# A change to a kernel

A Trainium2 kernel in Tile for eight cores. Each change is traced through the code before it is run; then its result is given, and at the end why.

## The inputs

From the reference program:

~~~python
kernel_name = 'mk_vit_tower_cls_d1_tok_img1024_r4_0a2d14'
~~~

The reference program's inputs, by name, type and shape, before any split over the cores:

~~~text
x: bfloat16 [64, 3, 96, 96]
cls_tok: bfloat16 [1, 1, 256]
L0_tok_W: bfloat16 [256, 768]
L0_tok_b: bfloat16 [256]
L0_attn_W_key: bfloat16 [256, 256]
L0_attn_W_query: bfloat16 [256, 256]
L0_attn_W_value: bfloat16 [256, 256]
L0_attn_W_proj: bfloat16 [256, 256]
L0_ffn_weight: bfloat16 [256, 256]
L0_ffn_bias: bfloat16 [256]
~~~

## The kernel

This version passes the check below.

~~~python
import ml_dtypes
import numpy as np
from concourse import bass_isa
import concourse.tile as tile
from concourse import mybir
from concourse import replica_groups as rg
F32 = mybir.dt.float32
BF16 = mybir.dt.bfloat16
OP = mybir.AluOpType
ACT = mybir.ActivationFunctionType
AX = mybir.AxisListType
REDMAX = bass_isa.ReduceOp.max
GROUPS = [list(range(8))]
T = 37
NT = 8 * T
H = NT // 2
U = 99
def input_shard_spec():
    return {"x": (("core_a", "core_b", "hbm"), None, None, None)}
def _consts():
    import jax.numpy as jnp
    d = 128
    w = jnp.power(10000.0 * jnp.ones(d, dtype=jnp.float32), 2.0 * jnp.arange(d, dtype=jnp.float32) / d)
    pos = np.asarray(jnp.stack([jnp.sin(w), jnp.cos(w)], axis=1).reshape(-1), dtype=np.float32)
    pos = np.concatenate([pos - pos.mean(), pos.mean(keepdims=True)])
    hi = pos.astype(ml_dtypes.bfloat16)
    lo = (pos - hi.astype(np.float32)).astype(ml_dtypes.bfloat16)
    cls = (np.arange(NT) % T) == 0
    ind = np.stack([~cls / 256.0, cls / 256.0, ~cls * 1.0, ~cls * 1.0]).astype(ml_dtypes.bfloat16)
    return np.stack([hi, lo]), ind
def _peer(arm):
    me = arm.logical
    root = rg.logical_to_physical_core_id(me - me % 8, arm.node_id_4)
    peer = rg.CoreAddress.from_physical(root)
    mask = rg.get_dma_mask_from_physical(arm.pa.phys, root)
    return peer.pnc, peer.rid, mask
def kernel(tc: tile.TileContext, ins: dict, outs: list) -> None:
    nc = tc.nc
    cpos, cind = _consts()
    cdram = (nc.inline_tensor(cpos, name="kpos"), nc.inline_tensor(cind, name="kind"))
    with tc.sbuf_pool(name="sb", bufs=1) as sb, tc.psum_pool(name="ps", bufs=1) as pool:
        n = [0]
        def ps(shape, dt, name, bank):
            n[0] += 1
            return pool.tile(shape, dt, name=f"{name}_{n[0]}", tag=f"{name}_{n[0]}", offset=2048 * bank)
        every = sb.tile([128, 32], F32, name="every")
        G = sb.tile([U, 7, 3, 256], BF16, name="G")
        every2 = sb.tile([128, 24], F32, name="every2")
        G2 = sb.tile([U, 8, 768], BF16, name="G2")
        with tc.collective(replica_groups=GROUPS, shared_outs=[every[:], G[:], every2[:], G2[:]], sems=6) as cc:
            with tc.manual_schedule():
                _main(tc, nc, ins, outs[0], cdram, sb, ps, every, G, every2, G2, cc)
def _main(tc, nc, ins, out, cdram, sb, ps, every, G, every2, G2, cc):
    v, s, g, pe, sy = nc.vector, nc.scalar, nc.gpsimd, nc.tensor, nc.sync
    x = ins["x"]
    W = sb.tile([128, 2, 768], BF16, name="W")
    xs = sb.tile([96, 3, 768], BF16, name="xs")
    def load_x(eng, c):
        eng.dma_start(out=xs[:, c, :], in_=x[:, c, :, :].rearrange("n h w -> n (h w)").rearrange("n (k f) -> n k f", f=768))
    wn = {}
    def load_w(eng, name):
        t = sb.tile([128, 2, 256], BF16, name="n_" + name)
        eng.dma_start(out=t[:], in_=ins[name][:, :].rearrange("(h p) c -> p h c", p=128))
        wn[name] = t
    s.preload_act_table_set("natural_log_exp_and_others")
    sy.dma_start(out=W[:], in_=ins["L0_tok_W"][:, :].rearrange("(h p) d -> p h d", p=128))
    load_x(s, 0)
    load_x(sy, 1)
    load_x(s, 2)
    load_w(sy, "L0_attn_W_key")
    ind = sb.tile([4, NT], BF16, name="ind")
    crow = sb.tile([4, 257], BF16, name="crow")
    s.dma_start(out=crow[2:4], in_=cdram[0][:, :])
    s.dma_start(out=ind[:], in_=cdram[1][:, :])
    load_w(s, "L0_attn_W_query")
    load_w(sy, "L0_attn_W_value")
    load_w(sy, "L0_attn_W_proj")
    load_w(sy, "L0_ffn_weight")
    warm = sb.tile([128, 512], BF16, name="warm")
    v.memset(warm[:], 0.0)
    identf = sb.tile([128, 128], F32, name="identf")
    v.memset(identf[:], 0.0)
    rb = sb.tile([2, 256], BF16, name="rb")
    fb = sb.tile([1, 256], BF16, name="fb")
    g.dma_start(out=rb[0:1], in_=ins["L0_tok_b"][:].rearrange("(o c) -> o c", o=1))
    g.dma_start(out=rb[1:2], in_=ins["cls_tok"][0, :, :])
    g.affine_select(out=identf[:], in_=identf[:], pattern=[[1, 128]], compare_op=OP.not_equal, fill=1.0, base=0, channel_multiplier=-1)
    g.dma_start(out=fb[:], in_=ins["L0_ffn_bias"][:].rearrange("(o c) -> o c", o=1))
    pwarm = ps([128, 512], F32, "pwarm", 7)
    for _ in range(7):
        pe.matmul(pwarm[:], warm[:, 0:128], warm[:], start=True, stop=True)
    cmat = sb.tile([128, 2, 256], BF16, name="cmat")
    v.memset(cmat[:], -1.0 / 256.0)
    ones = sb.tile([128, 128], BF16, name="ones")
    v.memset(ones[:], 1.0 / 256.0)
    ident = sb.tile([128, 128], BF16, name="ident")
    v.tensor_copy(out=ident[:], in_=identf[:])
    for kt in range(2):
        v.tensor_scalar(out=cmat[:, kt, kt * 128 : kt * 128 + 128], in0=identf[:], scalar1=-1.0 / 256.0, scalar2=None, op0=OP.add)
    par = sb.tile([128, 2], F32, name="par")
    for r in range(2):
        v.tensor_reduce(out=par[:, r : r + 1], in_=identf[:].rearrange("p (h r d) -> p r h d", r=2, d=16)[:, r], axis=AX.XY, op=OP.add)
    ones1 = sb.tile([1, 128], BF16, name="ones1")
    epsc = sb.tile([128, 1], F32, name="epsc")
    sel = sb.tile([64, 2, 64], BF16, name="sel")
    mrow = sb.tile([64, 8, T], BF16, name="mrow")
    onesblk = sb.tile([128, 32], BF16, name="onesblk")
    vblk = sb.tile([128, 8, 8, 32], BF16, name="vblk")
    dT = sb.tile([128, 2, 300], BF16, name="dT")
    sq = sb.tile([128, 2, NT], BF16, name="sq")
    xn = [sb.tile([128, 2, H + 27], BF16, name=f"xn{i}") for i in range(2)]
    km = [sb.tile([128, 2, 4, 2, 64], BF16, name=f"km{i}") for i in range(2)]
    qT = [sb.tile([128, 2, H], BF16, name=f"qT{i}") for i in range(2)]
    OT = sb.tile([128, 300, 2], BF16, name="OT")
    mean = sb.tile([1, 300], BF16, name="mean")
    xq = sb.tile([128, 3, 2, 100], BF16, name="xq")
    am = sb.tile([128, 4], F32, name="am")
    wa0 = sb.tile([128, 1], F32, name="wa0")
    wa = sb.tile([128, 4], F32, name="wa")
    g.memset(epsc[:], 1e-5)
    g.memset(ones1[:], 1.0)
    g.memset(mrow[:], 0.0)
    g.affine_select(out=mrow[:], in_=mrow[:], pattern=[[0, 8], [1, T]], compare_op=OP.is_ge, fill=-1e30, base=0, channel_multiplier=-1)
    def pool_rest():
        g.partition_all_reduce(wa[:, 0:1], wa0[:], channels=128, reduce_op=REDMAX)
        for r in range(2):
            g.tensor_copy(out=sel[:, r, :], in_=identf[0:64, 0:64])
        for i in range(2):
            g.memset(xn[i][:, :, H:], 0.0)
            g.memset(km[i][:].rearrange("p h n r k -> p (h n r) k")[:, :, T:64], 0.0)
        g.memset(dT[:, :, NT:], 0.0)
        g.memset(OT[:, NT:], 0.0)
        g.memset(mean[:, NT:], 0.0)
        g.memset(am[:], 1e-12)
        g.memset(onesblk[:], 0.0)
        g.memset(onesblk[0:64, 0:16], 256.0)
        g.memset(onesblk[64:128, 16:32], 256.0)
        g.memset(vblk[:], 0.0)
    xr = sb.tile([96, 3, 6, 128], BF16, name="xr")
    xT = sb.tile([128, 3, 6, 96], BF16, name="xT")
    wT = sb.tile([128, 6, 256], BF16, name="wT")
    Wv = W[:].rearrange("p h (a k c) -> p h c a k", a=2, c=3)
    def copy(eng, dst, src):
        eng.copy(out=dst, in_=src) if eng is s else eng.tensor_copy(out=dst, in_=src)
    def reorder(c):
        v.tensor_copy(
            out=xr[:, c].rearrange("p w (h q) -> p w h q", h=8),
            in_=xs[:, c, :].rearrange("p (h w q) -> p w h q", h=8, w=6),
        )
    def xprep(c, eng):
        px = ps([128, 6, 96], BF16, "px", 4 + c)
        for w in range(6):
            pe.transpose(out=px[:, w, :], in_=xr[:, c, w], identity=ident[0:96, 0:96])
        copy(eng, xT[:, c], px[:])
    wpm = sb.tile([128, 8], BF16, name="wpm")
    nm = sb.tile([128, 6], F32, name="nm")
    def wmeans():
        p = ps([128, 6], F32, "pcw", 0)
        for q in range(6):
            for kt in range(2):
                pe.matmul(p[:, q : q + 1], Wv[:, kt, q // 2, q % 2, :], ones[:, 0:1], start=(kt == 0), stop=(kt == 1))
        return p
    pws = {}
    def wprep(c):
        pw = ps([128, 2, 256], BF16, "pw", 1 + c)
        for a in range(2):
            for kt in range(2):
                pe.transpose(out=pw[:, a, kt * 128 : kt * 128 + 128], in_=Wv[:, kt, c, a, :], identity=ident[:])
        pws[c] = pw
    def wcopy(c):
        for a in range(2):
            q = 2 * c + a
            s.activation(out=wT[:, q, :], in_=pws[c][:, a], func=ACT.Identity, bias=nm[:, q : q + 1])
    def tpose(t, name, bank):
        p = ps([128, 2, 256], BF16, "p_" + name, bank)
        for kt in range(2):
            for hf in range(2):
                pe.transpose(out=p[:, kt, hf * 128 : hf * 128 + 128], in_=t[:, hf, kt * 128 : kt * 128 + 128], identity=ident[:])
        return p
    def wtile(name):
        return sb.tile([128, 2, 256], BF16, name="t_" + name)
    def scale_of(a):
        v.reciprocal(out=a[:, 1:2], in_=a[:, 0:1])
        v.tensor_scalar(out=a[:, 2:3], in0=a[:, 1:2], scalar1=448.0 * 2**20, scalar2=448.0 * 2**20, op0=OP.mult, op1=OP.min)
    wkT, wqT, wvT, wfT, wpc = wtile("wk"), wtile("wq"), wtile("wv"), wtile("wf"), wtile("wpc")
    wn_f = wn["L0_ffn_weight"]
    msum = sb.tile([2, 1], F32, name="msum")
    def patch(c, dst, lhs, start):
        for a in range(2):
            q = 2 * c + a
            rhs = xT[:, c].rearrange("p w (nh a) -> p a nh w", a=2)[:, a]
            for d, l in zip(dst, lhs(q)):
                pe.matmul(d, l, rhs, start=(start and q == 0), stop=False, skip_group_check=True)
    def inner(p):
        return p.rearrange("p (n t) -> p n t", t=T)[:, :, 1:T]
    pcw = wmeans()
    reorder(0)
    wprep(0)
    v.tensor_scalar(out=nm[:], in0=pcw[:], scalar1=-1.0, scalar2=None, op0=OP.mult)
    v.tensor_copy(out=wpm[:, 2:8], in_=pcw[:])
    wcopy(0)
    reorder(1)
    reorder(2)
    xprep(0, v)
    wprep(1)
    wcopy(1)
    xprep(1, v)
    wprep(2)
    wcopy(2)
    v.tensor_reduce(out=msum[:], in_=rb[:], axis=AX.X, op=OP.add)
    xprep(2, v)
    v.tensor_scalar(out=crow[0:2, 0:256], in0=rb[:], scalar1=256.0, scalar2=msum[:], op0=OP.mult, op1=OP.subtract)
    v.tensor_copy(out=crow[0:2, 256:257], in_=msum[:])
    pd = ps([128, 2, 512], F32, "pd", 0)
    pdv = [inner(pd[:, hf, 0:NT]) for hf in range(2)]
    def patch_d(c):
        patch(c, pdv, lambda q: [wT[:, q, hf * 128 : hf * 128 + 128] for hf in range(2)], True)
    def rows(dst, lhs):
        pe.matmul(inner(dst[:, 0:NT]), lhs, inner(ind[:]), start=False, stop=True, skip_group_check=True)
        pe.matmul(dst[:, 0:NT:T], lhs, ind[:, 0:NT:T], start=True, stop=True, skip_group_check=True)
    for c in range(3):
        patch_d(c)
    for hf in range(2):
        rows(pd[:, hf], crow[:, hf * 128 : hf * 128 + 128])
    v.tensor_reduce(out=wa0[:], in_=wn_f[:], axis=AX.XY, op=OP.max, apply_absolute_value=True)
    wp = wn["L0_attn_W_proj"]
    pfb = ps([128, 260], F32, "pfb", 7)
    pe.matmul(pfb[0:U, 0:256], ones1[:, 0:U], fb[:], start=True, stop=True)
    fbb = sb.tile([U, 256], F32, name="fbb")
    pwk = tpose(wn["L0_attn_W_key"], "wk", 4)
    pwq = tpose(wn["L0_attn_W_query"], "wq", 5)
    for kt in range(2):
        for hf in range(2):
            pe.matmul(pfb[:, 256 + kt : 257 + kt], wp[:, hf, kt * 128 : kt * 128 + 128], ones[:, 0:1], start=(hf == 0), stop=(hf == 1))
    pool_rest()
    cut = (slice(0, H), slice(H, NT))
    rs = sb.tile([128, NT], F32, name="rs")
    pvar = [ps([128, H + 8], F32, "pvar", 2 + i) for i in range(2)]
    for i, c in enumerate(cut):
        s.activation(out=sq[:, :, c], in_=pd[:, :, c], func=ACT.Square)
        for kt in range(2):
            pe.matmul(pvar[i][:, 0:H], ones[:], sq[:, kt, c], start=(kt == 0), stop=(kt == 1))
    copy(s, fbb[:], pfb[0:U, 0:256])
    copy(s, wpm[:, 0:2], pfb[:, 256:258])
    for i, c in enumerate(cut):
        s.activation(out=rs[:, c], in_=pvar[i][:, 0:H], func=ACT.Ln, bias=epsc[:])
        s.activation(out=rs[:, c], in_=rs[:, c], func=ACT.Exp, scale=-0.5)
    copy(v, wkT[:], pwk[:])
    v.tensor_copy(out=dT[:, :, 0:NT], in_=pd[:, :, 0:NT])
    copy(v, wqT[:], pwq[:])
    def normal(i):
        c = cut[i]
        v.tensor_tensor(out=xn[i][:, :, 0:H], in0=dT[:, :, c], in1=rs[:, c].rearrange("p (o c) -> p o c", o=1).to_broadcast([128, 2, H]), op=OP.mult)
    def qk(w, i, name, bank):
        p = ps([128, 2, H], F32, name, bank)
        for hf in range(2):
            for kt in range(2):
                pe.matmul(p[:, hf, :], w[:, kt, hf * 128 : hf * 128 + 128], xn[i][:, kt, 0:H], start=(kt == 0), stop=(kt == 1))
        return p
    def kevac(p, i, r, eng):
        src = p[:].rearrange("p h (n t) -> p h n t", t=T)
        dst = km[i][:, :, :, r, 0:T]
        m = par[:, r : r + 1]
        if eng is s:
            s.activation(out=dst, in_=src, func=ACT.Copy, scale=m)
        else:
            v.tensor_scalar(out=dst, in0=src, scalar1=m, scalar2=None, op0=OP.mult)
    def qevac(p, i):
        v.tensor_copy(out=qT[i][:], in_=p[:])
    pv = {}
    def vmat(i, b0, b1):
        for r, b in enumerate((b0, b1)):
            pv[i, r] = ps([128, 4, 128], F32, "pv", b)
        for n in range(4):
            for kt in range(2):
                for r in range(2):
                    pe.matmul(pv[i, r][64 * r : 64 * r + 64, n, :], xn[i][:, kt, n * T : n * T + 64], wvT[:, kt].rearrange("p (h r d) -> p r h d", r=2, d=16)[:, r], start=(kt == 0), stop=(kt == 1))
    def vevac(i, r, eng):
        rows = slice(64 * r, 64 * r + 64)
        dst = vblk[rows, 4 * i : 4 * i + 4, :, 16 * r : 16 * r + 16].rearrange("p n h d -> p (n h) d")
        copy(eng, dst, pv[i, r][rows].rearrange("p n (h d) -> p (n h) d", d=16))
    E = [[sb.tile([128, 4, 2, 2, T], BF16, name=f"E{i}{b}") for b in range(2)] for i in range(2)]
    rec = sb.tile([128, 2, 4, 2, T], F32, name="rec")
    pS, pD, pO = {}, {}, {}
    span = sb.tile([128, 8], F32, name="span")
    def masks(i, b, bank):
        pS[i, b] = ps([128, 2, 512], F32, "pS", bank)
        for j in range(2):
            pe.matmul(pS[i, b][:, j, 0:NT], sel[:].rearrange("p a k -> p (a k)"), mrow[:].rearrange("p a q -> p (a q)"), start=True, stop=False, skip_group_check=True)
    def scores(i, b):
        for n in range(4):
            for hf in range(2):
                for j in range(2):
                    r = slice(32 * (2 * b + j), 32 * (2 * b + j) + 32)
                    pe.matmul(
                        pS[i, b][:, j, (n * 2 + hf) * T : (n * 2 + hf) * T + T],
                        km[i][r, hf, n].rearrange("p r k -> p (r k)"), qT[i][r, hf, n * T : n * T + T],
                        start=False, stop=True, skip_group_check=True,
                    )
    def exps(i, b):
        s.activation(
            out=E[i][b][:].rearrange("p n j h q -> p j n (h q)"),
            in_=pS[i, b][:, :, 0:NT].rearrange("p j (n c) -> p j n c", n=4), func=ACT.Exp, scale=1.0 / 1024.0,
            accum_out=span[:, 2 * i + b : 2 * i + b + 1],
        )
    def denominators(i):
        for j in range(4):
            pe.matmul(pD[i][32 * j : 32 * j + 32, 0:NT], onesblk[:], E[i][j // 2][:, :, j % 2].rearrange("p n h q -> p n (h q)"), start=True, stop=True)
    def values(i):
        for n in range(4):
            for hf in range(2):
                for j in range(4):
                    pe.matmul(
                        pO[i][32 * j : 32 * j + 32, (n * 2 + hf) * T : (n * 2 + hf) * T + T],
                        vblk[:, 4 * i + n, 4 * hf + j, :], E[i][j // 2][:, n, j % 2, hf, :], start=True, stop=True,
                    )
    def rlog(i):
        s.activation(out=rec[:, i].rearrange("p n h q -> p (n h q)"), in_=pD[i][:, 0:NT], func=ACT.Ln)
    def rexp(i):
        r = rec[:, i].rearrange("p n h q -> p (n h q)")
        s.activation(out=r, in_=r, func=ACT.Exp, scale=-1.0, accum_out=span[:, 4 + i : 5 + i])
    def normalise(i):
        v.tensor_tensor(
            out=OT[:, i * H : i * H + H, :].rearrange("p (n q) h -> p n h q", q=T),
            in0=pO[i][:, 0:NT].rearrange("p (n h q) -> p n h q", n=4, h=2), in1=rec[:, i], op=OP.mult,
        )
    R4, GRID = 1.0 + 2.0**-20, 1.5 * 2**14
    wq8 = sb.tile([128, 2, 256], BF16, name="wq8")
    wb = sb.tile([128, 2, 256], F32, name="wb")
    wr = sb.tile([128, 2, 256], F32, name="wr")
    masks(0, 0, 6)
    pc = ps([128, 2, 256], F32, "pc", 1)
    for kt in range(2):
        for hf in range(2):
            pe.matmul(pc[:, kt, :], wp[:, hf, kt * 128 : kt * 128 + 128], cmat[:, hf, :], start=(hf == 0), stop=(hf == 1))
    copy(s, wpc[:], pc[:])
    pwv = tpose(wn["L0_attn_W_value"], "wv", 0)
    normal(0)
    normal(1)
    copy(v, wvT[:], pwv[:])
    pkA = qk(wkT, 0, "pk", 2)
    pqA = qk(wqT, 0, "pq", 3)
    pkB = qk(wkT, 1, "pk", 0)
    pqB = qk(wqT, 1, "pq", 1)
    kevac(pkA, 0, 0, s)
    kevac(pkA, 0, 1, s)
    qevac(pqA, 0)
    masks(0, 1, 4)
    scores(0, 0)
    scores(0, 1)
    kevac(pkB, 1, 0, v)
    kevac(pkB, 1, 1, v)
    qevac(pqB, 1)
    masks(1, 0, 2)
    v.tensor_scalar(out=wa[:, 0:1], in0=wa[:, 0:1], scalar1=1e-12, scalar2=None, op0=OP.max)
    scale_of(wa)
    exps(0, 0)
    exps(0, 1)
    scores(1, 0)
    exps(1, 0)
    masks(1, 1, 6)
    scores(1, 1)
    exps(1, 1)
    vmat(0, 0, 1)
    vmat(1, 4, 5)
    pD[0] = ps([128, 512], F32, "pD", 2)
    denominators(0)
    vevac(0, 0, v)
    vevac(0, 1, s)
    rlog(0)
    pD[1] = ps([128, 512], F32, "pD", 6)
    denominators(1)
    vevac(1, 0, v)
    vevac(1, 1, v)
    rlog(1)
    rexp(0)
    rexp(1)
    pO[0] = ps([128, 512], F32, "pO", 3)
    values(0)
    tok = [slice(u * U, u * U + U) for u in range(3)]
    pd2 = [ps([U, 512], F32, "pd2", u) for u in (0, 1)]
    for u in range(2):
        for kt in range(2):
            pe.matmul(pd2[u][:, 0:256], dT[:, kt, tok[u]], cmat[:, kt, :], start=(kt == 0), stop=False)
    pwf = tpose(wn_f, "wf", 2)
    pO[1] = ps([128, 512], F32, "pO", 7)
    values(1)
    pd2.append(ps([U, 512], F32, "pd2", 4))
    for kt in range(2):
        pe.matmul(pd2[2][:, 0:256], dT[:, kt, tok[2]], cmat[:, kt, :], start=(kt == 0), stop=False)
    v.tensor_reduce(out=span[:, 6:7], in_=span[:, 0:6], axis=AX.X, op=OP.add)
    v.tensor_scalar(out=am[:, 3:4], in0=span[:, 6:7], scalar1=1e26, scalar2=0.5, op0=OP.is_lt, op1=OP.is_lt)
    normalise(0)
    normalise(1)
    s.activation(out=wb[:], in_=pwf[:], func=ACT.Copy, scale=wa[:, 2:3])
    v.scalar_tensor_tensor(out=wr[:], in0=wb[:], scalar=R4, in1=wb[:], op0=OP.mult, op1=OP.subtract)
    ssq = sb.tile([U, 3], F32, name="ssq")
    junk = sb.tile([U, 256], BF16, name="junk")
    def project(u):
        for kt in range(2):
            pe.matmul(pd2[u][:, 0:256], OT[:, tok[u], kt], wpc[:, kt, :], start=False, stop=(kt == 1))
    def square(u):
        s.activation(out=junk[:], in_=pd2[u][:, 0:256], func=ACT.Square, accum_out=ssq[:, u : u + 1])
    def peak(u):
        v.tensor_reduce(out=am[0:U, u : u + 1], in_=pd2[u][:, 0:256], axis=AX.X, op=OP.max, apply_absolute_value=True)
    project(0)
    square(0)
    peak(0)
    project(1)
    project(2)
    square(1)
    peak(2)
    square(2)
    peak(1)
    v.reciprocal(out=wa[:, 3:4], in_=wa[:, 2:3])
    v.tensor_scalar(out=wq8[:], in0=wr[:], scalar1=GRID, scalar2=GRID, op0=OP.add, op1=OP.subtract)
    r2 = sb.tile([U, 3], F32, name="r2")
    s.activation(out=r2[:], in_=ssq[:], func=ACT.Ln, scale=1.0 / 256.0, bias=epsc[0:U])
    s.activation(out=r2[:], in_=r2[:], func=ACT.Exp, scale=-0.5)
    v.tensor_tensor(out=am[0:U, 0:3], in0=am[0:U, 0:3], in1=r2[:], op=OP.mult)
    mine = sb.tile([128, 4], F32, name="mine")
    g.partition_all_reduce(mine[:], am[:], channels=128, reduce_op=REDMAX)
    inc = cc.remote_dma_broadcast_einops(every[:], mine[:], remote_sem=cc.sems[0], repeat="R p f -> S p (R f)")
    cc.wait_inc(cc.sems[0], inc, acquire=[every[:]])
    xh = sb.tile([U, 3, 256], BF16, name="xh")
    pxh = ps([128, 2, 512], BF16, "pxh", 3)
    pm = ps([1, 512], F32, "pm", 5)
    for c in range(3):
        patch(c, [inner(pm[:, 0:NT])], lambda q: [wpm[:, 2 + q : 3 + q]], True)
    rows(pm, crow[:, 256:257])
    copy(v, mean[:, 0:NT], pm[:, 0:NT])
    pmc = ps([U, 4], F32, "pmc", 6)
    mc = sb.tile([U, 4], F32, name="mc")
    for u in range(3):
        s.activation(out=xh[:, u], in_=pd2[u][:, 0:256], func=ACT.Copy, scale=r2[:, u : u + 1])
        for hf in range(2):
            pe.transpose(out=pxh[:, hf, u * 100 : u * 100 + U], in_=xh[:, u, hf * 128 : hf * 128 + 128], identity=ident[0:U, 0:U])
        if u == 0:
            for t in range(3):
                pe.matmul(pmc[:, t : t + 1], mean[:, tok[t]], ones1[:, 0:1], start=True, stop=False)
                for kt in range(2):
                    pe.matmul(pmc[:, t : t + 1], OT[:, tok[t], kt], wpm[:, kt : kt + 1], start=False, stop=(kt == 1))
    copy(s, mc[:, 0:3], pmc[:, 0:3])
    v.tensor_scalar(out=wa[:, 3:4], in0=wa[:, 3:4], scalar1=2.0**40, scalar2=None, op0=OP.mult)
    hb = [sb.tile([U, 256], F32, name=f"hb{u}") for u in range(3)]
    def residual(u):
        v.scalar_tensor_tensor(out=hb[u][:], in0=pd2[u][:, 0:256], scalar=mc[:, u : u + 1], in1=fbb[:], op0=OP.add, op1=OP.add)
    residual(0)
    residual(2)
    xa = sb.tile([128, 4], F32, name="xa")
    v.tensor_reduce(out=xa[:, 0:1], in_=every[:].rearrange("p (r f) -> p r f", f=4)[:, :, 0:3], axis=AX.XY, op=OP.max)
    scale_of(xa)
    residual(1)
    v.reciprocal(out=xa[:, 3:4], in_=xa[:, 2:3])
    qb = sb.tile([128, 3, 2, 100], F32, name="qb")
    qr = sb.tile([128, 3, 2, 100], F32, name="qr")
    deq = sb.tile([128, 1], F32, name="deq")
    ob = sb.tile([U, 3, 256], BF16, name="ob")
    pF = []
    for u in range(3):
        s.activation(out=qb[:, u, :, 0:U], in_=pxh[:, :, u * 100 : u * 100 + U], func=ACT.Copy, scale=xa[:, 2:3])
    for u in range(3):
        v.scalar_tensor_tensor(out=qr[:, u, :, 0:U], in0=qb[:, u, :, 0:U], scalar=R4, in1=qb[:, u, :, 0:U], op0=OP.mult, op1=OP.subtract)
        v.tensor_scalar(out=xq[:, u, :, 0:U], in0=qr[:, u, :, 0:U], scalar1=GRID, scalar2=GRID, op0=OP.add, op1=OP.subtract)
        if u == 0:
            v.tensor_tensor(out=deq[:], in0=xa[:, 3:4], in1=wa[:, 3:4], op=OP.mult)
        pF.append(ps([U, 256], F32, "pF", (2, 5, 7)[u]))
        for kt in range(2):
            pe.matmul(pF[u][:], xq[:, u, kt, 0:U], wq8[:, kt, :], start=(kt == 0), stop=(kt == 1))
        if u:
            v.scalar_tensor_tensor(out=ob[:, u - 1], in0=pF[u - 1][:], scalar=deq[0:U], in1=hb[u - 1][:], op0=OP.mult, op1=OP.add)
    v.scalar_tensor_tensor(out=ob[:, 2], in0=pF[2][:], scalar=deq[0:U], in1=hb[2][:], op0=OP.mult, op1=OP.add)
    redo = sb.tile([128, 1], mybir.dt.int32, name="redo")
    v.tensor_reduce(out=redo[:], in_=every[:].rearrange("p (r f) -> p r f", f=4)[:, :, 3], axis=AX.X, op=OP.max)
    of = out[:, :, :].rearrange("n t c -> (n t) c")
    og = of.rearrange("(r t) c -> r t c", t=NT)
    for arm in tc.SwitchCoreId(engines=[mybir.EngineType.Pool, mybir.EngineType.SP, mybir.EngineType.Activation]):
        r = arm.logical % 8
        if r == 0:
            total = 0
            for k in range(1, 8):
                kp = rg.logical_to_physical_core_id(arm.logical + k, arm.node_id_4)
                total += bin(rg.get_dma_mask_from_physical(kp, arm.pa.phys)).count("1")
            def own(u):
                m = U if u < 2 else U - 1
                s.dma_start(out=of[u * U : u * U + m, :], in_=ob[0:m, u])
            def others(u):
                m = U if u < 2 else U - 1
                cc.wait_inc(cc.sems[1 + u], total, acquire=[G[:, :, u, :]])
                sy.dma_start(out=og[1:8, u * U : u * U + m, :].rearrange("r p c -> p r c"), in_=G[0:m, :, u, :])
            for u in range(3):
                own(u)
            for u in range(3):
                others(u)
        else:
            pnc, rid, mask = _peer(arm)
            for u in range(3):
                cc.remote_dma(G[:, r - 1, u], ob[:, u], remote_sem=cc.sems[1 + u], pid=pnc, routing_id=rid, dma_engine_mask=mask)
    flag = nc.values_load(redo[0:1, 0:1], skip_runtime_bounds_check_because="the flag is a maximum of zeros and ones")
    with tc.If(flag > 0):
        for n in range(8):
            i, m = n // 4, n % 4
            pz = ps([T, 2, 512], F32, "pz", 0)
            for hf in range(2):
                for j in range(4):
                    c = slice(128 * j, 128 * j + 128)
                    r = slice(32 * j, 32 * j + 32)
                    pe.matmul(pz[:, hf, c], mrow[:, 0, :], sel[:].rearrange("p a k -> p (a k)"), start=True, stop=False, skip_group_check=True)
                    pe.matmul(pz[:, hf, c], qT[i][r, hf, m * T : m * T + T], km[i][r, hf, m].rearrange("p r k -> p (r k)"), start=False, stop=True, skip_group_check=True)
            pz16 = pz[:].rearrange("p h (g k) -> p (h g) k", k=64)
            mx = sb.tile([T, 16], F32, name=f"mx{n}")
            sh = sb.tile([T, 16, 64], F32, name=f"sh{n % 2}_{n}", tag=f"sh{n % 2}")
            eq = sb.tile([T, 8, 128], BF16, name=f"eq{n % 2}_{n}", tag=f"eq{n % 2}")
            v.tensor_reduce(out=mx[:], in_=pz16, axis=AX.X, op=OP.max)
            v.tensor_tensor(out=sh[:], in0=pz16, in1=mx[:].rearrange("p (g o) -> p g o", o=1).to_broadcast([T, 16, 64]), op=OP.subtract)
            s.activation(out=eq[:].rearrange("p g k -> p (g k)"), in_=sh[:].rearrange("p g k -> p (g k)"), func=ACT.Exp, scale=1.0 / 1024.0)
            pt = ps([128, 8, T + 1], BF16, "pt", 2)
            for k in range(8):
                pe.transpose(out=pt[:, k, 0:T], in_=eq[:, k], identity=ident[0:T, 0:T])
            for b in range(2):
                v.tensor_copy(out=E[i][b][:, m], in_=pt[:].rearrange("p (h b j) q -> p b j h q", h=2, b=2)[:, b, :, :, 0:T])
        for i in range(2):
            pD[i] = ps([128, 512], F32, "pD", 3)
            denominators(i)
            rlog(i)
            rexp(i)
            pO[i] = ps([128, 512], F32, "pO", 4)
            values(i)
            normalise(i)
        for u in range(3):
            pd2[u] = ps([U, 512], F32, "pd2", 5 + u)
            for kt in range(2):
                pe.matmul(pd2[u][:, 0:256], dT[:, kt, tok[u]], cmat[:, kt, :], start=(kt == 0), stop=False)
            project(u)
            square(u)
            peak(u)
        s.activation(out=r2[:], in_=ssq[:], func=ACT.Ln, scale=1.0 / 256.0, bias=epsc[0:U])
        s.activation(out=r2[:], in_=r2[:], func=ACT.Exp, scale=-0.5)
        v.tensor_tensor(out=am[0:U, 0:3], in0=am[0:U, 0:3], in1=r2[:], op=OP.mult)
        mine2 = sb.tile([128, 3], F32, name="mine2")
        g.partition_all_reduce(mine2[:], am[:, 0:3], channels=128, reduce_op=REDMAX)
        inc = cc.remote_dma_broadcast_einops(every2[:], mine2[:], remote_sem=cc.sems[4], repeat="R p f -> S p (R f)")
        cc.wait_inc(cc.sems[4], inc, acquire=[every2[:]])
        v.tensor_reduce(out=xa[:, 0:1], in_=every2[:], axis=AX.X, op=OP.max)
        scale_of(xa)
        v.reciprocal(out=xa[:, 3:4], in_=xa[:, 2:3])
        v.tensor_tensor(out=deq[:], in0=xa[:, 3:4], in1=wa[:, 3:4], op=OP.mult)
        pmc = ps([U, 4], F32, "pmc", 0)
        for u in range(3):
            pe.matmul(pmc[:, u : u + 1], mean[:, tok[u]], ones1[:, 0:1], start=True, stop=False)
            for kt in range(2):
                pe.matmul(pmc[:, u : u + 1], OT[:, tok[u], kt], wpm[:, kt : kt + 1], start=False, stop=(kt == 1))
        copy(s, mc[:, 0:3], pmc[:, 0:3])
        for u in range(3):
            residual(u)
            s.activation(out=xh[:, u], in_=pd2[u][:, 0:256], func=ACT.Copy, scale=r2[:, u : u + 1])
            pxh = ps([128, 2, 100], BF16, "pxh", 1)
            for hf in range(2):
                pe.transpose(out=pxh[:, hf, 0:U], in_=xh[:, u, hf * 128 : hf * 128 + 128], identity=ident[0:U, 0:U])
            s.activation(out=qb[:, u, :, 0:U], in_=pxh[:, :, 0:U], func=ACT.Copy, scale=xa[:, 2:3])
            v.scalar_tensor_tensor(out=qr[:, u, :, 0:U], in0=qb[:, u, :, 0:U], scalar=R4, in1=qb[:, u, :, 0:U], op0=OP.mult, op1=OP.subtract)
            v.tensor_scalar(out=xq[:, u, :, 0:U], in0=qr[:, u, :, 0:U], scalar1=GRID, scalar2=GRID, op0=OP.add, op1=OP.subtract)
            pF[u] = ps([U, 256], F32, "pF", 2)
            for kt in range(2):
                pe.matmul(pF[u][:], xq[:, u, kt, 0:U], wq8[:, kt, :], start=(kt == 0), stop=(kt == 1))
            v.scalar_tensor_tensor(out=ob[:, u], in0=pF[u][:], scalar=deq[0:U], in1=hb[u][:], op0=OP.mult, op1=OP.add)
        inc = cc.remote_dma_broadcast_einops(G2[:], ob[:].rearrange("p u c -> p (u c)"), remote_sem=cc.sems[5], repeat="R p f -> S p R f")
        cc.wait_inc(cc.sems[5], inc, acquire=[G2[:]])
        for u in range(3):
            m = U if u < 2 else U - 1
            sy.dma_start(out=og[:, u * U : u * U + m, :].rearrange("r p c -> p r c"), in_=G2[0:m, :, u * 256 : u * 256 + 256])
~~~

## The check

Each version is built for the chip and then run in the instruction-level simulator with its race detector on. The run must end, and the outputs must be finite and agree with the reference within bounds. A version can fail by a data race, a semaphore race, a deadlock, NaN or inf, wrong values, a read of memory that it has not written, or a refusal by the build. The simulator fills memory that was never written with NaN and refuses most reads of bytes that still belong to an earlier tile. Tile gives a tile its slot at its first write; tiles of one tag take their slots in the order in which the code first writes them, while other ready work may be reordered; a deadlock over slots is found when the kernel is built. The race detector takes semaphore waits and drains, with what follows from them, as order. Queue order serves between TensorE's matmuls and transposes, except in the row-tile case below; on another engine it does not order a compute instruction's write after an earlier compute instruction's read, whatever the distance. It also counts as data races, when nothing orders them, two engines on one PSUM bank and 32-partition quadrant, reads included; two matmuls from different row tiles of one tiling mode into one bank and quadrant; and two Pool instructions in which different Q7 cores both read or both write the same 16 partitions, the cores being counted from each operand's start partition. A wait on an engine's compute instruction covers its earlier compute instructions. Most reads of SBUF or PSUM bytes last written under another tensor's name are refused, padding included.

## Change 1, to the kernel above

~~~diff
--- before.py
+++ after.py
@@ -389,7 +389,7 @@
     for kt in range(2):
         pe.matmul(pd2[2][:, 0:256], dT[:, kt, tok[2]], cmat[:, kt, :], start=(kt == 0), stop=False)
     v.tensor_reduce(out=span[:, 6:7], in_=span[:, 0:6], axis=AX.X, op=OP.add)
-    v.tensor_scalar(out=am[:, 3:4], in0=span[:, 6:7], scalar1=1e26, scalar2=0.5, op0=OP.is_lt, op1=OP.is_lt)
+    v.tensor_scalar(out=am[:, 3:4], in0=span[:, 6:7], scalar1=0.0, scalar2=0.5, op0=OP.is_lt, op1=OP.is_lt)
     normalise(0)
     normalise(1)
     s.activation(out=wb[:], in_=pwf[:], func=ACT.Copy, scale=wa[:, 2:3])
~~~

### Trace

1. One hunk, one line: the `tensor_scalar` that writes `am[:, 3:4]` from `span[:, 6:7]` has `scalar1=0.0` where it had `scalar1=1e26`. No bank, tag, semaphore or shape is altered.

2. What does the flag become? It is `(span < scalar1) < 0.5`. `span[:, 0:6]` holds `accum_out` sums of `Exp`, four from `exps` and two from `rexp`. An exponential is never negative, so `span < 0.0` gives 0, and `0 < 0.5` gives 1. Before, an ordinary sum gave 1 and then 0. So column 3 is 1.0 on every partition of every core. `mine` carries it, `every` gathers it, `redo` becomes 1, and `tc.If(flag > 0)` is entered on all eight cores. The verdict is about the redo body.

3. Could cores disagree and hang? `redo` is a maximum over all ranks and each rank sends 1, so all enter. `cc.sems[4]` and `cc.sems[5]` have one broadcast and one `wait_inc` each, on `every2` and `G2`, which nothing else uses. No core is missing and no early arrival overwrites data still being read. Closed.

4. Scores for n=0: i=0, m=0. `pz` is `[T, 2, 512]` F32, 4096 bytes, banks 0 and 1. The mask product of `mrow[:, 0, :]` and `sel` gives `mrow[k, q]` at (q, r, k), -1e30 for k > q. The score adds q·k for block j. At n=3 m=3; at n=7 i=1, m=3, and `m * T` ends at 148 = H. Each `start=True` clears the bits of the bank in the written quadrants but keeps data, and earlier columns are already finished, so nothing accumulates wrongly.

5. Do row tiles collide? Scores for j=0 and j=1 have K=32 at partitions 0 and 32, both into bank `hf`, quadrants 0 and 1. The Trainium skill says different row tiles must not access one bank together. Between them, however, stands the j=1 mask, K=64 on rows 0 to 63, a different tiling mode into the same bank. The rule of the check names row tiles of one mode; score 0 to mask 1 and mask 1 to score 1 each cross modes, where queue order serves. The chain orders the scores, provided the detector follows it. This remains the riskiest place.

6. Softmax: `mx` is the maximum over 64 keys of each of 16 (hf, j, r) groups. Key 0 is unmasked for every query, so `sh` is at most 0 and masked keys give exp of about -1e27, which is 0. No NaN arises. `tensor_tensor` has one PSUM input, `pz16`, the other being `mx` in SBUF.

7. Transpose: `pt[:, k, 0:T]` has 37 bf16 outputs, odd. The Trainium skill says a lone last slot is paired with zero; the stride `T + 1` leaves a pad at element 37, and rows start every 76 bytes, 4-byte aligned. The copies read `0:T` only. The order (h b j) matches `E[i][b][:, m]` as j, h, q. Closed.

8. Are banks reused safely? `pz` at 0–1 follows old `pd2[0]`, `pd2[1]`, whose readers `residual` and the `xh` copies are recorded; `pt` 2, `pD` 3, `pO` 4 and new `pd2` 5–7 follow finished tiles likewise. Tile makes those releases wait, as it does between loop trips. `denominators` and `values` use column tiles at K=128, not row tiles.

9. Is old state consumed twice? `am[0:U, 0:3]` is rewritten by `peak` before the `r2` multiply; `ssq`, `mc`, `hb` and `xa` are rewritten too. `wa[:, 3:4]` has its 2^40 factor once, and only `deq` is recomputed from it. `dT`, `qT`, `km`, `vblk` and `mean` are unchanged. The attention result is the same softmax, with bf16 rounding, so values stay close.

10. Do the two output passes conflict? Redo writes `ob` after `own` or `remote_dma` read it, and `og` after the first stores. Both are tracked tile or tensor dependencies, for which Tile emits semaphores. Token rows use m = 99, 99, 98, total 296. Whether other cores' `out` is separate memory is not printed; nothing printed shows sharing.

11. Weighing: the change forces the fallback everywhere, and the fallback recomputes the right answer. The remaining risk is step 5, closed by the interleaved `sel` mask matmul, with the repeated store to `out` second. A pass is forecast; a data race on `pz` would be the first failure.

Verdict before the run: it passes the check (chance of passing: 69 in 100).

### Result

The version failed with a data race.

~~~text
concourse.bass_interp.WorkerRaceCondition: Worker process crashed during simulation: 1 (exit code 1), 3 (exit code 1), 4 (exit code 1), 5 (exit code 1), 6 (exit code 1), 7 (exit code 1), 8 (exit code 1)
Worker 1 raised bass_rust.PsumBankConflict: PSUM bank conflict (core 0): PE WRITE(pz_43_2630) and the earlier PE WRITE(pz_43_2630) both use PSUM bank 0, partitions 0-31, and nothing orders them: the earlier instruction is PE instruction #658 and engine PE is only synchronized with PE instructions through #654. PSUM collision: two Tensor Engine matmuls from different row tiles (stationary operands at SBUF partitions 0 and 32, tiling mode 32x64) write the same PSUM bank quadrant (partitions 0-36 and 0-36) without ordering. The PE array runs different row tiles of one tiling mode concurrently; on [cut]
Prior Instruction I-2632 :  PE Matmult out=[dt.float32@pz_43_2630_set:[[1024, 37], [1, 128]]] in=[dt.bfloat16@km0_171_set:[[1024, 32], [1, 128]], dt.bfloat16@qT0_173_set:[[296, 32], [1, 37]]] start_tensor_calc=False stop_tensor_calc=True tile_size=(32, 64) tile_position=(0, 0) ldweights=False  layer=timed_kernel
Current Instruction I-2634 :  PE Matmult out=[dt.float32@pz_43_2630_set+128:[[1024, 37], [1, 128]]] in=[dt.bfloat16@km0_171_set+32768:[[1024, 32], [1, 128]], dt.bfloat16@qT0_173_set+9472:[[296, 32], [1, 37]]] start_tensor_calc=False stop_tensor_calc=True tile_size=(32, 64) tile_position=(32, 0) ldweights=False  layer=timed_kernel
Prior Instruction Traceback:
File "kernel.py", line 52, in kernel
_main(tc, nc, ins, outs[0], cdram, sb, ps, every, G, every2, G2, cc)
File "kernel.py", line 509, in _main
pe.matmul(pz[:, hf, c], qT[i][r, hf, m * T : m * T + T], km[i][r, hf, m].rearrange("p r k -> p (r k)"), start=False, stop=True, skip_group_check=True)
~~~

## Trying a fix

Step 5 named the place but closed it wrongly. Prior I-2632 is the score for `j=0`, position (0, 0); current I-2634, at `pz` column 128, is the one for `j=1`, position (32, 0). Both have tile size (32, 64) and write bank 0, quadrants 0 and 1. The mask matmul between them, likely I-2633, is in another mode and does not order them: PE is synchronized only through #654, while the earlier write is #658. The message is cut after "on". `pz[:, hf, c]` brings all four row tiles into each bank; `scalar1=0.0` only makes that body run. A repair must give each `j` its own bank, as `scores` does with its `j` index. Four banks suffice. The (h j) order of the readers must follow, and `pt` moves to bank 4.

~~~diff
--- before.py
+++ after.py
@@ -501,23 +501,23 @@
         for n in range(8):
             i, m = n // 4, n % 4
-            pz = ps([T, 2, 512], F32, "pz", 0)
+            pz = ps([T, 4, 512], F32, "pz", 0)
             for hf in range(2):
                 for j in range(4):
-                    c = slice(128 * j, 128 * j + 128)
+                    c = slice(128 * hf, 128 * hf + 128)
                     r = slice(32 * j, 32 * j + 32)
-                    pe.matmul(pz[:, hf, c], mrow[:, 0, :], sel[:].rearrange("p a k -> p (a k)"), start=True, stop=False, skip_group_check=True)
-                    pe.matmul(pz[:, hf, c], qT[i][r, hf, m * T : m * T + T], km[i][r, hf, m].rearrange("p r k -> p (r k)"), start=False, stop=True, skip_group_check=True)
-            pz16 = pz[:].rearrange("p h (g k) -> p (h g) k", k=64)
+                    pe.matmul(pz[:, j, c], mrow[:, 0, :], sel[:].rearrange("p a k -> p (a k)"), start=True, stop=False, skip_group_check=True)
+                    pe.matmul(pz[:, j, c], qT[i][r, hf, m * T : m * T + T], km[i][r, hf, m].rearrange("p r k -> p (r k)"), start=False, stop=True, skip_group_check=True)
+            pz16 = pz[:, :, 0:256].rearrange("p j (g k) -> p j g k", k=64)
             mx = sb.tile([T, 16], F32, name=f"mx{n}")
             sh = sb.tile([T, 16, 64], F32, name=f"sh{n % 2}_{n}", tag=f"sh{n % 2}")
             eq = sb.tile([T, 8, 128], BF16, name=f"eq{n % 2}_{n}", tag=f"eq{n % 2}")
-            v.tensor_reduce(out=mx[:], in_=pz16, axis=AX.X, op=OP.max)
-            v.tensor_tensor(out=sh[:], in0=pz16, in1=mx[:].rearrange("p (g o) -> p g o", o=1).to_broadcast([T, 16, 64]), op=OP.subtract)
+            v.tensor_reduce(out=mx[:].rearrange("p (j g) -> p j g", j=4), in_=pz16, axis=AX.X, op=OP.max)
+            v.tensor_tensor(out=sh[:].rearrange("p (j g) k -> p j g k", j=4), in0=pz16, in1=mx[:].rearrange("p (j g o) -> p j g o", j=4, o=1).to_broadcast([T, 4, 4, 64]), op=OP.subtract)
             s.activation(out=eq[:].rearrange("p g k -> p (g k)"), in_=sh[:].rearrange("p g k -> p (g k)"), func=ACT.Exp, scale=1.0 / 1024.0)
-            pt = ps([128, 8, T + 1], BF16, "pt", 2)
+            pt = ps([128, 8, T + 1], BF16, "pt", 4)
             for k in range(8):
                 pe.transpose(out=pt[:, k, 0:T], in_=eq[:, k], identity=ident[0:T, 0:T])
             for b in range(2):
-                v.tensor_copy(out=E[i][b][:, m], in_=pt[:].rearrange("p (h b j) q -> p b j h q", h=2, b=2)[:, b, :, :, 0:T])
+                v.tensor_copy(out=E[i][b][:, m], in_=pt[:].rearrange("p (b j h) q -> p b j h q", b=2, j=2)[:, b, :, :, 0:T])
         for i in range(2):
             pD[i] = ps([128, 512], F32, "pD", 3)
~~~

Bank `j` now receives scores only from row tile `32 * j`, so no two row tiles of the 32-row mode share a bank. `pz` takes banks 0 to 3 and `pt` bank 4; earlier tiles there are finished, and `pD`, `pO` come later. The block order becomes (j, h) in `sh`, `eq` and `pt`, and the copy into `E` keeps it. The chief risk is a hidden fault later in the body, such as the second stores to `out`, which never ran before. Chance of passing: 66 in 100.

The patched version passed the check.

The pass confirms that the redo body, run on all eight cores by `scalar1=0.0`, now gives no race and values within bounds. It was not run on a chip. The patch cures the fault and keeps the change whole. It gives up two more PSUM banks, 2 and 3, to `pz`, which moves `pt` to bank 4. The text before the patch said that a repair must give each `j` its own bank; that was too strict, since a wait between the scores of different row tiles would order them as well. No other printed place needs the same repair. The number I-2633 for the mask was a guess, and was marked likely.

## Why change 1 failed

The deciding rule is in the check and in the Trainium skill's page on PSUM: two matmuls from different row tiles of one tiling mode may not write one bank and quadrant at the same time, and software must order them. Before the change, the threshold 1e26 left the flag 0 for ordinary sums, so the body of `tc.If(flag > 0)` was built but skipped. The page measured error 1004 for such pairs at 4 or more columns. Whether the mask keeps this pair apart on a chip was not run, so harm there is inferred.

The trace in hindsight. Step 5 closed the pair with "each cross modes, where queue order serves. The chain orders the scores". It assumed that queue order across a mode change adds up to an order between two row tiles of the same mode. The check says queue order serves "except in the row-tile case below", and no semaphore wait stands between the two scores. The kernel's own `scores` showed the layout that the patched version adopts: `pS[i, b][:, j, ...]`, a bank for each j. `values`, with four column tiles in one bank, uses K=128 and is no precedent.

Step 11 ranked `pz` as the first failure, but named the mask as the closing line. Step 4 had the banks right and did not ask which row tiles share one. Its banks 0 and 1 and the (h b j) order of step 7 hold for the failing version; the patched version uses banks 0 to 3 and the order (b j h).

To carry over. When a change makes a dormant branch run, list each matmul's row tile and PSUM bank there; two row tiles of one mode that write one bank and quadrant need a wait or an explicit drain between them, or outputs that no longer share that bank and quadrant, and a matmul of another mode between them did not count as order.
